# First full version of a metaformer block: row attention and a routed top-2 expert FFN in one raw Bass program with hand-placed semaphores

A Trainium2 kernel in raw Bass, reviewed for correctness before it was run.

## The reference

~~~python
import numpy as np
import jax
import jax.numpy as jnp
def _softmax(x, axis=-1):
    return jax.nn.softmax(x, axis=axis)
def _gelu(x):
    return jax.nn.gelu(x, approximate=True)
def _silu(x):
    return jax.nn.silu(x)
def _sigmoid(x):
    return jax.nn.sigmoid(x)
def _layernorm(x, axis=-1, eps=1e-05):
    m = jnp.mean(x, axis=axis, keepdims=True)
    v = jnp.var(x, axis=axis, keepdims=True)
    return (x - m) / jnp.sqrt(v + eps)
def _scatter_add(tgt, idx, src, axis=0):
    return tgt.at[idx].add(src)
def _segment_sum(src, seg, n):
    return jax.ops.segment_sum(src, seg, n)
kernel_name = 'mk_metaformer_d1_conv_nchw512_r4_29a44b'
def setup_inputs(seed: int=0):
    np.random.seed(seed)
    _w = jnp.asarray
    def _rec_inputs():
        import jax
        import jax.numpy as jnp
        _gk = jax.random.key(seed)
        x = -0.0003482 + 1 * jax.random.normal(jax.random.fold_in(_gk, 1), (4, 128, 24, 24), jnp.float32)
        return x
    x = _rec_inputs()
    def _L0_conv_setup():
        import jax, jax.numpy as jnp
        import numpy as np
        HEADS = 8
        DIM = 128
        SCALE = (DIM // HEADS) ** (-0.5)
        key = jax.random.key(seed)
        k1, k2, k3, k4 = jax.random.split(key, 4)
        B, C, H, W = (4, DIM, 24, 24)
        x = jax.random.normal(k1, (B, C, H, W), dtype=jnp.float32)
        w_qkv = jax.random.normal(k2, (3 * DIM, DIM), dtype=jnp.float32) * DIM ** (-0.5)
        w_out = jax.random.normal(k3, (DIM, DIM), dtype=jnp.float32) * DIM ** (-0.5)
        b_out = jax.random.normal(k4, (DIM,), dtype=jnp.float32) * 0.01
        return {'x': x, 'w_qkv': w_qkv, 'w_out': w_out, 'b_out': b_out}
    _L0_conv_all = _L0_conv_setup()
    _L0_conv_in = {k: v for k, v in _L0_conv_all.items() if k in ('w_qkv', 'w_out', 'b_out')}
    del _L0_conv_all
    def _L0_ffn_setup():
        import jax, jax.numpy as jnp
        import numpy as np
        K = 2
        key = jax.random.key(seed)
        k1, k2, k3, k4 = jax.random.split(key, 4)
        B, L, D, H, E = (8, 256, 128, 256, 16)
        x = jax.random.normal(k1, (B, L, D), dtype=jnp.float32)
        W_gate = jax.random.normal(k2, (D, E), dtype=jnp.float32) * 0.02
        W1 = jax.random.normal(k3, (E, D, H), dtype=jnp.float32) * 0.02
        W2 = jax.random.normal(k4, (E, H, D), dtype=jnp.float32) * 0.02
        return {'x': x, 'W_gate': W_gate, 'W1': W1, 'W2': W2}
    _L0_ffn_all = _L0_ffn_setup()
    _L0_ffn_in = {k: v for k, v in _L0_ffn_all.items() if k in ('W_gate', 'W1', 'W2')}
    del _L0_ffn_all
    return {'x': x, 'L0_conv_w_qkv': _L0_conv_in['w_qkv'], 'L0_conv_w_out': _L0_conv_in['w_out'], 'L0_conv_b_out': _L0_conv_in['b_out'], 'L0_ffn_W_gate': _L0_ffn_in['W_gate'], 'L0_ffn_W1': _L0_ffn_in['W1'], 'L0_ffn_W2': _L0_ffn_in['W2']}
def reference(x, L0_conv_w_qkv, L0_conv_w_out, L0_conv_b_out, L0_ffn_W_gate, L0_ffn_W1, L0_ffn_W2):
    import jax
    import jax.numpy as jnp
    def _L0_conv_ref(x, w_qkv, w_out, b_out):
        import jax, jax.numpy as jnp
        import numpy as np
        HEADS = 8
        DIM = 128
        SCALE = (DIM // HEADS) ** (-0.5)
        b, c, h, w = x.shape
        heads = HEADS
        d = c // heads
        qkv = jnp.einsum('bchw,oc->bohw', x, w_qkv)
        qkv = qkv.reshape(b, 3, heads, d, h, w)
        qkv = jnp.transpose(qkv, (1, 0, 2, 4, 5, 3))
        q, k, v = (qkv[0], qkv[1], qkv[2])
        dots = jnp.einsum('bhxid,bhxjd->bhxij', q, k) * SCALE
        attn = jax.nn.softmax(dots, axis=-1)
        out = jnp.einsum('bhxij,bhxjd->bhxid', attn, v)
        out = jnp.transpose(out, (0, 1, 4, 2, 3)).reshape(b, heads * d, h, w)
        out = jnp.einsum('bchw,oc->bohw', out, w_out) + b_out[None, :, None, None]
        return out
    def _L0_ffn_ref(x, W_gate, W1, W2):
        import jax, jax.numpy as jnp
        import numpy as np
        K = 2
        B, L, D = x.shape
        E = W_gate.shape[1]
        xf = x.reshape(-1, D)
        T = xf.shape[0]
        probs = jax.nn.softmax(xf @ W_gate, axis=-1)
        top_g, top_i = jax.lax.top_k(probs, K)
        gates = jnp.zeros((T, E), dtype=x.dtype).at[jnp.arange(T)[:, None], top_i].set(top_g)
        def step(y, params):
            W1e, W2e, ge = params
            h = jax.nn.gelu(xf @ W1e, approximate=False)
            return (y + ge[:, None] * (h @ W2e), None)
        y0 = jnp.zeros((T, D), dtype=x.dtype)
        y, _ = jax.lax.scan(step, y0, (W1, W2, gates.T))
        return y.reshape(B, L, D)
    def _gn(v, G=32, eps=1e-05):
        B_, C_, H_, W_ = v.shape
        g = v.reshape(B_, G, C_ // G, H_, W_)
        m = jnp.mean(g, axis=(2, 3, 4), keepdims=True)
        s = jnp.var(g, axis=(2, 3, 4), keepdims=True)
        return ((g - m) / jnp.sqrt(s + eps)).reshape(v.shape)
    def _ln_c(v, eps=1e-06):
        m = jnp.mean(v, axis=1, keepdims=True)
        s = jnp.var(v, axis=1, keepdims=True)
        return (v - m) / jnp.sqrt(s + eps)
    def _ln_t(v, eps=1e-05):
        m = jnp.mean(v, axis=-1, keepdims=True)
        s = jnp.var(v, axis=-1, keepdims=True)
        return (v - m) / jnp.sqrt(s + eps)
    def _to_tokens(v):
        B_, C_, H_, W_ = v.shape
        return v.reshape(B_, C_, H_ * W_).transpose(0, 2, 1)
    def _from_tokens(t, like):
        B_, C_, H_, W_ = like.shape
        return t.transpose(0, 2, 1).reshape(B_, C_, H_, W_)
    x = x + _L0_conv_ref(_ln_c(x), L0_conv_w_qkv, L0_conv_w_out, L0_conv_b_out)
    t = _to_tokens(x)
    t = t + _L0_ffn_ref(_ln_t(t), L0_ffn_W_gate, L0_ffn_W1, L0_ffn_W2)
    x = _from_tokens(t, x)
    return x
_drawn_inputs = setup_inputs
def setup_inputs(seed=0):
    import zlib
    import numpy as np
    out = dict(_drawn_inputs(seed))
    spreads = {}
    factors = {'L0_conv_b_out': 5.786, 'L0_ffn_W_gate': 8.0, 'L0_ffn_W1': 8.0, 'L0_ffn_W2': 8.0}
    for name, (base, spread) in spreads.items():
        noise = np.random.default_rng([zlib.crc32(name.encode()), seed]).standard_normal(out[name].shape)
        drawn = base * np.exp(spread * noise) if base else spread * noise
        out[name] = jnp.asarray(drawn.astype(out[name].dtype))
    for name, factor in factors.items():
        out[name] = (out[name] * factor).astype(out[name].dtype)
    return out
~~~

## The kernel

A first version; none has passed the check yet.

The kernel runs channel LayerNorm, row-wise 8-head attention, output projection and residual over eight 288-token chunks, software-pipelined across PE, ACT, DVE and Pool with two-deep buffers. Each chunk also computes the token LayerNorm, the top-2 gates and a slot for every (token, choice), and scatters 132-wide rows into per-expert regions of a DRAM table. A tile table built from the expert counts then drives 52 tiles of 128 rows through dynamically addressed W1 and W2. Results are scattered back to one row per (choice, token), summed, transposed and added to the residual.

~~~python
from contextlib import ExitStack
import numpy as np
import concourse.bass as bass
from concourse import mybir
F32 = mybir.dt.float32
BF16 = mybir.dt.bfloat16
I32 = mybir.dt.int32
U32 = mybir.dt.uint32
ALU = mybir.AluOpType
ACT = mybir.ActivationFunctionType
AX = mybir.AxisListType
P = 128
B, C, H, W = 4, 128, 24, 24
HEADS = 8
HD = C // HEADS
SCALE = HD ** -0.5
E = 16
HID = 256
NHALF = HID // P
EPS_C = 1e-6
EPS_T = 1e-5
TOK = B * H * W
RG = 4
WP = 32
GT = RG * W
NG = 3
CT = NG * GT
CR = NG * RG
NCH = TOK // CT
HF = 2
HQ = HEADS // HF
NP = HEADS // 2
TOPK = 2
TS = 128
CAP = TOK + TS
RW = C + 4
ID, GATE = C, C + 1
NT = (TOPK * TOK + E * (TS - 1)) // TS + 1
AHEAD = 4
NTAB = NT + AHEAD
YROWS = TOPK * TOK
SKIP = 8192
def build(nc, x, w_qkv, w_out, b_out, w_gate, w1, w2, out):
    x_v = x.rearrange("b c h w -> c b (h w)")
    out_v = out.rearrange("b c h w -> c b (h w)")
    slots = nc.dram_tensor("slots", (E * CAP, RW), F32, kind="Internal").ap()
    y_rows = nc.dram_tensor("y_rows", (YROWS, C), F32, kind="Internal").ap()
    ctx = ExitStack()
    with ctx:
        def sb(name, shape, dt=F32):
            return ctx.enter_context(nc.sbuf_tensor(name, shape, dt))
        def sem(name):
            return ctx.enter_context(nc.semaphore(name))
        x_sb = sb("x_sb", [P, TOK])
        t_sb = sb("t_sb", [P, TOK])
        wqkv_sb = sb("wqkv_sb", [P, 3, C])
        wout_sb = sb("wout_sb", [P, C])
        wT = sb("wT", [P, 4, C])
        bo = sb("bo", [P, 1])
        wg = sb("wg", [P, E])
        wgc = sb("wgc", [P, E])
        w1_sb = sb("w1_sb", [P, E * HID])
        w2_sb = sb("w2_sb", [P, E * NHALF * C])
        ident = sb("ident", [P, P])
        cmat = sb("cmat", [P, P])
        avg = sb("avg", [P, P])
        tri = sb("tri", [GT, GT], BF16)
        ones = sb("ones", [GT, P], BF16)
        hmask = sb("hmask", [P, HEADS])
        kmask = sb("kmask", [P, HQ])
        hscale = sb("hscale", [P, HF, HQ])
        pmask = sb("pmask", [P, 2])
        iota_e = sb("iota_e", [P, E])
        ebase = sb("ebase", [P, E])
        ids = sb("ids", [GT, TOPK, NG])
        chunk_step = sb("chunk_step", [GT, TOPK, NG])
        carrier = sb("carrier", [1, 1])
        zero_c = sb("zero_c", [P, 1])
        eps_c = sb("eps_c", [P, 1])
        eps_t = sb("eps_t", [P, 1])
        lnv = sb("lnv", [P, CT])
        lnv2 = sb("lnv2", [GT, NG])
        pad_rows = sb("pad_rows", [P, RW])
        padid = sb("padid", [P, 1])
        sq = [sb(f"sq{i}", [P, CT]) for i in range(2)]
        rstd = sb("rstd", [P, CT])
        xn = [sb(f"xn{i}", [P, CR * WP]) for i in range(2)]
        qs = [sb(f"qs{i}", [P, CR * WP]) for i in range(2)]
        km = [sb(f"km{i}", [P, HQ, CT]) for i in range(2)]
        vs = [sb(f"vs{i}", [P, NG * C]) for i in range(2)]
        mx = sb("mx", [P, HF * NG * HQ])
        den = sb("den", [P, HF * NG * HQ])
        rden = sb("rden", [P, HF * NG * HQ])
        es = [sb(f"es{i}", [P, HF * NG * HQ, W]) for i in range(2)]
        ex = [sb(f"ex{i}", [P, HF * NG * HQ, WP]) for i in range(2)]
        exT = [sb(f"exT{i}", [P, HF * NG * HQ, WP]) for i in range(2)]
        av0 = sb("av0", [P, CT])
        o_sb = [sb(f"o_sb{i}", [P, CT]) for i in range(2)]
        tc = [sb(f"tc{i}", [P, CT]) for i in range(2)]
        bst = sb("bst", [GT, NG, 6])
        bmv = sb("bmv", [GT, NG, 2])
        rstd2 = sb("rstd2", [GT, NG])
        nmr = sb("nmr", [GT, NG])
        rows = [sb(f"rows{i}", [GT, TOPK, NG, RW]) for i in range(2)]
        lg = sb("lg", [GT, NG, E])
        m8 = sb("m8", [GT, NG, 8])
        i8 = sb("i8", [GT, NG, 8], U32)
        idx = sb("idx", [GT, TOPK, NG])
        nm0 = sb("nm0", [GT, NG])
        dm = sb("dm", [GT, NG])
        junk = sb("junk", [GT, NG, E])
        esum = sb("esum", [GT, NG])
        e2 = sb("e2", [GT, NG])
        oh = sb("oh", [GT, TOPK, NG * E])
        mt = sb("mt", [GT, NG, E], BF16)
        msum = sb("msum", [GT, E])
        macc = sb("macc", [GT, E])
        maccb = sb("maccb", [GT, E], BF16)
        posb = sb("posb", [GT, NG * E])
        prod = sb("prod", [GT, TOPK, NG * E])
        destf = sb("destf", [GT, TOPK * NG])
        dest = [sb(f"dest{i}", [GT, TOPK * NG], U32) for i in range(2)]
        rg = sb("rg", [GT, NG])
        iota_t = sb("iota_t", [P, NTAB])
        iota_p = sb("iota_p", [P, 1])
        cnt = sb("cnt", [P, E])
        nt_i = sb("nt_i", [P, E], I32)
        nt_f = sb("nt_f", [P, E])
        ct_f = sb("ct_f", [P, E])
        one_e = sb("one_e", [P, E])
        past = sb("past", [P, NTAB, E + 1])
        tw = sb("tw", [P, NTAB, E])
        first = sb("first", [P, NTAB])
        c_t = sb("c_t", [P, NTAB])
        e_t = sb("e_t", [P, NTAB])
        j128 = sb("j128", [P, NTAB])
        start = sb("start", [P, NTAB])
        skip = sb("skip", [P, NTAB])
        e_c = sb("e_c", [P, NTAB])
        rowoff = sb("rowoff", [P, NTAB], I32)
        woff = sb("woff", [P, NTAB], I32)
        xs = [sb(f"xs{i}", [P, RW]) for i in range(AHEAD)]
        xT = [sb(f"xT{i}", [P, TS]) for i in range(2)]
        h_sb = [sb(f"h_sb{i}", [P, HID]) for i in range(2)]
        hT = [sb(f"hT{i}", [P, HID]) for i in range(2)]
        y_sb = [sb(f"y_sb{i}", [P, C]) for i in range(AHEAD)]
        ret = [sb(f"ret{i}", [P, 1], U32) for i in range(AHEAD)]
        NY = TOK // P
        FB = 4
        YB = [(m, min(m + FB, NY)) for m in range(0, NY, FB)]
        yk = sb("yk", [P, TOPK, NY * C])
        ysum = sb("ysum", [P, NY * C])
        fin = x_sb
        ps = ctx.enter_context(nc.psum_tensor("ps", [P, 8 * 512], F32))
        def bank(i, n=512, p=P):
            return ps[0:p, i * 512:i * 512 + n]
        XC_K, VAR_Q, S0, AV0, V_B, PJ_B, TR_B, RT_B = 0, 1, 2, 4, 4, 5, 6, 7
        LG = ps[0:GT, RT_B * 512:RT_B * 512 + NG * E]
        POS = ps[0:GT, RT_B * 512 + 64:RT_B * 512 + 64 + NG * E]
        CNT = ps[0:P, RT_B * 512 + 128:RT_B * 512 + 128 + E]
        s_view = ps[:, S0 * 512:(S0 + 2) * 512].rearrange("p (f n) -> p f n", f=HF)[:, :, 0:NG * HQ * W] \
            .rearrange("p f (a j) -> p f a j", j=W)
        av_view = ps[:, AV0 * 512:(AV0 + 4) * 512].rearrange("p (r n) -> p r n", r=RG)[:, :, 0:2 * NG * W] \
            .rearrange("p r (a n) -> p r a n", a=2)
        s_cst = sem("s_cst")
        s_cstv = sem("s_cstv")
        s_carrier = sem("s_carrier")
        s_masks = sem("s_masks")
        s_xin = [sem(f"s_xin{i}") for i in range(2)]
        s_win = sem("s_win")
        s_w1 = sem("s_w1")
        s_w2 = sem("s_w2")
        s_pre = sem("s_pre")
        s_wtp = sem("s_wtp")
        s_wt = sem("s_wt")
        s_v = sem("s_v")
        s_xc = sem("s_xc")
        s_sq = sem("s_sq")
        s_var = sem("s_var")
        s_xn = sem("s_xn")
        s_qp = sem("s_qp")
        s_kp = sem("s_kp")
        s_q = sem("s_q")
        s_km = sem("s_km")
        s_vp = sem("s_vp")
        s_vs = sem("s_vs")
        s_s = sem("s_s")
        s_sub = sem("s_sub")
        s_e = sem("s_e")
        s_et = sem("s_et")
        s_av = sem("s_av")
        s_av0 = sem("s_av0")
        s_o = sem("s_o")
        s_pj = sem("s_pj")
        s_t = sem("s_t")
        s_tcp = sem("s_tcp")
        s_tr = sem("s_tr")
        s_lg = sem("s_lg")
        s_st = sem("s_st")
        s_rows = sem("s_rows")
        s_m0 = sem("s_m0")
        s_mt = sem("s_mt")
        s_gx = sem("s_gx")
        s_pos = sem("s_pos")
        s_pb = sem("s_pb")
        s_macc = sem("s_macc")
        s_meta = sem("s_meta")
        s_scat = [sem(f"s_scat{i}") for i in range(2)]
        s_cnt = sem("s_cnt")
        s_tab = sem("s_tab")
        s_ld = [sem(f"s_ld{i}") for i in range(AHEAD)]
        s_trx = sem("s_trx")
        s_xT = sem("s_xT")
        s_h = sem("s_h")
        s_g = sem("s_g")
        s_th = sem("s_th")
        s_hT = sem("s_hT")
        s_yp = sem("s_yp")
        s_y = sem("s_y")
        s_ret = sem("s_ret")
        s_ysc = [sem(f"s_ysc{i}") for i in range(AHEAD)]
        s_yk = [sem(f"s_yk{i}") for i in range(len(YB))]
        s_ys = sem("s_ys")
        s_yt = sem("s_yt")
        s_fin = sem("s_fin")
        s_out = sem("s_out")
        s_rs, s_mx, s_den, s_rden, s_nrm, s_bst, s_bmv, s_rs2, s_lgs, s_m8, s_i8, s_idx, s_oh, s_ms, s_ma, \
            s_pr, s_df, s_rg, s_ids, s_lnv, s_lnv2 = [sem(f"s_{k}") for k in (
                "rs", "mx", "den", "rden", "nrm", "bst", "bmv", "rs2", "lgs", "m8", "i8", "idx", "oh", "ms",
                "ma", "pr", "df", "rg", "ids", "lnv", "lnv2")]
        NCST = 12
        TPI = 2
        FPI = AHEAD
        block = ctx.enter_context(nc.Block())
        @block.sync
        def _(sp):
            sp.dma_start(wqkv_sb[:, :, :], w_qkv.rearrange("(a o) c -> o a c", a=3)).then_inc(s_win, 16)
            sp.dma_start(x_sb[:, 0:TOK // B], x_v[:, 0, :]).then_inc(s_xin[0], 16)
            sp.dma_start(wout_sb[:, :], w_out).then_inc(s_win, 16)
            sp.dma_start(bo[:, :], b_out.rearrange("(c a) -> c a", a=1)).then_inc(s_win, 16)
            sp.dma_start(wg[:, :], w_gate).then_inc(s_win, 16)
            sp.dma_start(x_sb[:, TOK // B:].rearrange("c (b n) -> c b n", b=B - 1),
                         x_v[:, 1:, :]).then_inc(s_xin[1], 16)
            sp.wait_ge(s_cstv, 2)
            sp.dma_start(slots.rearrange("(e p) w -> p e w", e=E)[0:TS, :, :],
                         pad_rows[:, :].unsqueeze(1).broadcast_to([P, E, RW])).then_inc(s_pre, 16)
            sp.wait_ge(s_tab, 1)
            sp.wait_ge(s_pre, 16)
            sp.wait_ge(s_scat[0], 16 * TOPK * NG * NCH // 2)
            sp.wait_ge(s_scat[1], 16 * TOPK * NG * NCH // 2)
            for u in range(AHEAD):
                off = sp.value_load(rowoff[0:1, u:u + 1], min_val=0, max_val=E * CAP - TS)
                sp.dma_start(xs[u][:, :], slots[bass.DynSlice(off, TS), :]).then_inc(s_ld[u], 16)
            with sp.Fori(0, NT // FPI) as i:
                for u in range(FPI):
                    t = i * FPI + u
                    off = sp.value_load(rowoff[0:1, bass.DynSlice(t + AHEAD, 1)], min_val=0, max_val=E * CAP - TS)
                    sp.wait_ge(s_trx, t + 1)
                    sp.wait_ge(s_ret, t + 1)
                    sp.wait_ge(s_y, t + 1)
                    sp.dma_start(xs[u][:, :], slots[bass.DynSlice(off, TS), :]).then_inc(s_ld[u], 16)
            for u in range(AHEAD):
                sp.wait_ge(s_ysc[u], 16 * (NT // FPI))
                sp.wait_ge(s_ld[u], 16 * (NT // FPI + 1))
            y_v = y_rows.rearrange("(k n p) d -> p k n d", k=TOPK, p=P)
            for b, (n0, n1) in enumerate(YB):
                for k in range(TOPK):
                    sp.dma_start(yk[:, k, n0 * C:n1 * C].rearrange("p (n d) -> p n d", d=C),
                                 y_v[:, k, n0:n1, :]).then_inc(s_yk[b], 16)
            for b in range(B):
                sp.wait_ge(s_fin, -(-(b + 1) * (TOK // B) // (FB * P)))
                sp.dma_start(out_v[:, b, :], fin[:, b * (TOK // B):(b + 1) * (TOK // B)]).then_inc(s_out, 16)
            sp.wait_ge(s_out, 16 * B)
        @block.gpsimd
        def _(pool):
            g = nc.gpsimd
            g.memset(chunk_step[:, :, :], float(CT))
            g.memset(ident[:, :], 0.0).then_inc(s_cst, 1)
            g.memset(tri[:, :], 0.0).then_inc(s_cst, 1)
            g.memset(hmask[:, :], 1.0).then_inc(s_cst, 1)
            pool.wait_ge(s_cst, 3)
            g.affine_select(out=ident[:, :], in_=ident[:, :], compare_op=ALU.not_equal, fill=1.0,
                            base=0, pattern=[[-1, P]], channel_multiplier=1).then_inc(s_cst, 1)
            g.affine_select(out=tri[:, :], in_=tri[:, :], compare_op=ALU.is_ge, fill=1.0,
                            base=0, pattern=[[-1, GT]], channel_multiplier=1).then_inc(s_cst, 1)
            g.affine_select(out=hmask[:, :], in_=hmask[:, :], compare_op=ALU.is_ge, fill=0.0,
                            base=0, pattern=[[-HD, HEADS]], channel_multiplier=1).then_inc(s_cst, 1)
            pool.wait_ge(s_cst, 6)
            g.affine_select(out=hmask[:, :], in_=hmask[:, :], compare_op=ALU.is_ge, fill=0.0,
                            base=HD - 1, pattern=[[HD, HEADS]], channel_multiplier=-1).then_inc(s_cst, 1)
            exact = dict(allow_small_or_imprecise_dtypes=True)
            g.iota(iota_e[:, :], pattern=[[1, E]], base=0, channel_multiplier=0, **exact).then_inc(s_cst, 1)
            g.iota(ebase[:, :], pattern=[[CAP, E]], base=0, channel_multiplier=0, **exact).then_inc(s_cst, 1)
            g.iota(ids[:, :, :], pattern=[[TOK, TOPK], [GT, NG]], base=0, channel_multiplier=1,
                   **exact).then_inc(s_cst, 1)
            g.iota(iota_t[:, :], pattern=[[1, NTAB]], base=0, channel_multiplier=0, **exact).then_inc(s_cst, 1)
            g.iota(iota_p[:, :], pattern=[[0, 1]], base=0, channel_multiplier=1, **exact).then_inc(s_cst, 1)
            pool.wait_ge(s_pre, 16)
            with pool.Fori(0, NCH // TPI) as i:
                for c in range(TPI):
                    n = i * TPI + c
                    pool.wait_ge(s_rows, n + 1)
                    pool.wait_ge(s_meta, n + 1)
                    g.tensor_tensor(ids[:, :, :], ids[:, :, :], chunk_step[:, :, :], ALU.add).then_inc(s_ids, 1)
                    for k in range(TOPK):
                        for gr in range(NG):
                            g.indirect_dma_start(
                                out=slots[:, :],
                                out_offset=bass.IndirectOffsetOnAxis(
                                    ap=dest[c][:, k * NG + gr:k * NG + gr + 1], axis=0),
                                in_=rows[c][:, k, gr, :], in_offset=None).then_inc(s_scat[c], 16)
            with pool.Fori(0, NT // FPI) as i:
                for u in range(FPI):
                    t = i * FPI + u
                    pool.wait_ge(s_y, t + 1)
                    pool.wait_ge(s_ret, t + 1)
                    pool.wait_ge(s_carrier, t)
                    g.tensor_tensor(carrier[:, :], zero_c[0:1, :], zero_c[0:1, :], ALU.add).then_inc(s_carrier, 1)
                    g.indirect_dma_start(
                        out=y_rows[:, :],
                        out_offset=bass.IndirectOffsetOnAxis(ap=ret[u][:, 0:1], axis=0),
                        in_=y_sb[u][:, :], in_offset=None,
                        bounds_check=YROWS - 1, oob_is_err=False).then_inc(s_ysc[u], 16)
        @block.scalar
        def _(act):
            a = nc.scalar
            act.dma_start(w1_sb[:, :].rearrange("d (e h) -> d e h", e=E),
                          w1.rearrange("e d h -> d e h")).then_inc(s_w1, 16)
            act.dma_start(w2_sb[:, :].rearrange("p (e f d) -> p e f d", e=E, f=NHALF),
                          w2.rearrange("e (f p) d -> p e f d", f=NHALF)).then_inc(s_w2, 16)
            act.preload_act_table_set("natural_log_exp_and_others")
            act.wait_ge(s_cst, NCST)
            act.wait_ge(s_wtp, 1)
            a.activation(wT[:, :, :], bank(1).rearrange("p (a c) -> p a c", a=4), ACT.Copy).then_inc(s_wt, 1)
            act.wait_ge(s_wtp, 2)
            a.activation(wgc[:, :], bank(0, E), ACT.Copy).then_inc(s_wt, 1)
            def norm_q_k_v(n, c):
                act.wait_ge(s_km, n)
                act.wait_ge(s_xc, n + 1)
                a.activation(sq[c][:, :], bank(XC_K, CT), ACT.Square).then_inc(s_sq, 1)
            def channel_rstd(n):
                act.wait_ge(s_var, n + 1)
                act.wait_ge(s_xn, n)
                a.activation(lnv[:, :], bank(VAR_Q, CT), ACT.Ln, bias=eps_c[:, 0:1]).then_inc(s_lnv, 1)
                act.wait_ge(s_lnv, n + 1)
                a.activation(rstd[:, :], lnv[:, :], ACT.Exp, scale=-0.5).then_inc(s_rs, 1)
            def token_rstd(n):
                act.wait_ge(s_bmv, n + 1)
                a.activation(lnv2[:, :], bmv[:, :, 1], ACT.Ln, bias=eps_t[0:GT, 0:1]).then_inc(s_lnv2, 1)
                act.wait_ge(s_lnv2, n + 1)
                a.activation(rstd2[:, :], lnv2[:, :], ACT.Exp, scale=-0.5).then_inc(s_rs2, 1)
            def masked_keys(n, c):
                act.wait_ge(s_kp, n + 1)
                for hq in range(HQ):
                    last = a.activation(km[c][:, hq, :], bank(XC_K, CT), ACT.Identity,
                                        bias=zero_c[:, 0:1], scale=kmask[:, hq:hq + 1])
                last.then_inc(s_km, 1)
            def values(n, c):
                act.wait_ge(s_vp, n + 1)
                a.activation(vs[c][:, :], bank(V_B, NG * C), ACT.Copy).then_inc(s_vs, 1)
            def exps(n, c):
                act.wait_ge(s_sub, n + 1)
                a.activation(ex[c][:, :, 0:W], es[c][:, :, :], ACT.Exp).then_inc(s_e, 1)
            def first_heads(n, c):
                act.wait_ge(s_av, n + 1)
                a.activation(av0[:, :].rearrange("p (r n) -> p r n", r=RG), av_view[:, :, 0, :], ACT.Identity,
                             bias=zero_c[:, 0:1], scale=pmask[:, 0:1]).then_inc(s_av0, 1)
            def keep_t(n, c):
                act.wait_ge(s_t, n + 1)
                a.activation(t_sb[:, bass.ds(n * CT, CT)], tc[c][:, :], ACT.Copy).then_inc(s_tcp, 1)
            def normed_rows(n, c, done):
                act.wait_ge(s_st, n + 1)
                act.wait_ge(s_scat[c], done)
                for k in range(TOPK):
                    for gr in range(NG):
                        last = a.activation(rows[c][:, k, gr, 0:C],
                                            ps[0:GT, TR_B * 512 + gr * P:TR_B * 512 + gr * P + C], ACT.Identity,
                                            bias=nmr[:, gr:gr + 1], scale=rstd2[:, gr:gr + 1])
                last.then_inc(s_rows, 1)
            def gate_exps(n, c):
                act.wait_ge(s_m0, n + 1)
                for gr in range(NG):
                    a.activation(junk[:, gr, :], lg[:, gr, :], ACT.Exp, bias=nm0[:, gr:gr + 1],
                                 accum_out=esum[:, gr:gr + 1])
                a.activation(e2[:, :], dm[:, :], ACT.Exp).then_inc(s_gx, 1)
            def chunk(n, c, done, more):
                o = 1 - c
                if more:
                    norm_q_k_v(n + 1, o)
                    channel_rstd(n + 1)
                first_heads(n, c)
                if more:
                    masked_keys(n + 1, o)
                keep_t(n, c)
                token_rstd(n)
                if more:
                    values(n + 1, o)
                normed_rows(n, c, done)
                if more:
                    exps(n + 1, o)
                gate_exps(n, c)
            act.wait_ge(s_cstv, 2)
            norm_q_k_v(0, 0)
            channel_rstd(0)
            masked_keys(0, 0)
            values(0, 0)
            exps(0, 0)
            with act.Fori(0, NCH // TPI - 1) as i:
                for c in range(TPI):
                    chunk(i * TPI + c, c, i * (16 * TOPK * NG), True)
            for c in range(TPI):
                chunk(NCH - TPI + c, c, 16 * TOPK * NG * (NCH // TPI - 1), c + 1 < TPI)
            def take_xT(t, q):
                act.wait_ge(s_trx, t + 1)
                if not isinstance(t, int) or t >= 2:
                    act.wait_ge(s_h, t - 1)
                a.activation(xT[q][:, :], bank(q, TS), ACT.Copy).then_inc(s_xT, 1)
            def gelu(t, q):
                act.wait_ge(s_h, t + 1)
                if not isinstance(t, int) or t >= 2:
                    act.wait_ge(s_th, t - 1)
                a.activation(h_sb[q][:, :], bank(2 + q, HID), ACT.Gelu).then_inc(s_g, 1)
            take_xT(0, 0)
            take_xT(1, 1)
            gelu(0, 0)
            with act.Fori(0, NT // FPI) as i:
                for u in range(FPI):
                    t = i * FPI + u
                    take_xT(t + 2, u % 2)
                    act.wait_ge(s_h, t + 2)
                    act.wait_ge(s_th, t)
                    a.activation(h_sb[(u + 1) % 2][:, :], bank(2 + (u + 1) % 2, HID), ACT.Gelu).then_inc(s_g, 1)
        @block.vector
        def _(dve):
            v = nc.vector
            v.memset(zero_c[:, :], 0.0)
            v.memset(eps_c[:, :], EPS_C)
            v.memset(eps_t[:, :], EPS_T)
            v.memset(pad_rows[:, :], 0.0).then_inc(s_cstv, 1)
            dve.wait_ge(s_cstv, 1)
            v.memset(pad_rows[:, ID:ID + 1].bitcast(I32), SKIP)
            v.memset(avg[:, :], 1.0 / C)
            v.memset(ones[:, :], 1.0)
            v.memset(one_e[:, :], 1.0)
            v.memset(macc[:, :], 0.0)
            v.memset(maccb[:, :], 0.0)
            v.memset(past[:, :, 0:1], 1.0)
            for c in range(2):
                v.memset(xn[c][:, :], 0.0)
                v.memset(qs[c][:, :], 0.0)
                v.memset(ex[c][:, :, :], 0.0)
                v.memset(rows[c][:, :, :, C:], 0.0)
            dve.wait_ge(s_cst, NCST)
            for f in range(HF):
                v.tensor_scalar(hscale[:, f, :], hmask[:, f * HQ:(f + 1) * HQ], SCALE, None,
                                ALU.mult).then_inc(s_masks, 1)
            v.tensor_reduce(pmask[:, :], hmask[:, :].rearrange("c (p a) -> c a p", a=2), AX.X,
                            ALU.add).then_inc(s_masks, 1)
            dve.wait_ge(s_masks, 3)
            v.tensor_tensor(kmask[:, :], hscale[:, 0, :], hscale[:, 1, :], ALU.add)
            v.tensor_scalar(cmat[:, :], ident[:, :], -1.0 / C, None, ALU.add).then_inc(s_cstv, 1)
            def layer_norm(n, c):
                dve.wait_ge(s_rs, n + 1)
                v.tensor_tensor(xn[c][:, :].rearrange("p (a w) -> p a w", w=WP)[:, :, 0:W],
                                bank(XC_K, CT).rearrange("p (a w) -> p a w", w=W),
                                rstd[:, :].rearrange("p (a w) -> p a w", w=W), ALU.mult).then_inc(s_xn, 1)
            def queries(n, c):
                dve.wait_ge(s_qp, n + 1)
                v.tensor_copy(qs[c][:, :].rearrange("p (a w) -> p a w", w=WP)[:, :, 0:W],
                              bank(VAR_Q, CT).rearrange("p (a w) -> p a w", w=W)).then_inc(s_q, 1)
            NS = HF * NG * HQ
            def row_max(n, c):
                dve.wait_ge(s_s, n + 1)
                v.tensor_reduce(mx[:, :].rearrange("p (f a) -> p f a", f=HF), s_view, AX.X,
                                ALU.max).then_inc(s_mx, 1)
                dve.wait_ge(s_mx, n + 1)
                v.tensor_tensor(es[c][:, :, :].rearrange("p (f a) j -> p f a j", f=HF), s_view,
                                mx[:, :].rearrange("p (f a) -> p f a", f=HF).unsqueeze(3)
                                .broadcast_to([P, HF, NG * HQ, W]), ALU.subtract).then_inc(s_sub, 1)
            def row_sum(n, c):
                dve.wait_ge(s_e, n + 1)
                v.tensor_reduce(den[:, :], ex[c][:, :, 0:W], AX.X, ALU.add).then_inc(s_den, 1)
            def normalise(n, c):
                dve.wait_ge(s_den, n + 1)
                v.reciprocal(rden[:, :], den[:, :]).then_inc(s_rden, 1)
            def spread(n, c):
                dve.wait_ge(s_rden, n + 1)
                v.tensor_tensor(ex[c][:, :, 0:W], ex[c][:, :, 0:W],
                                rden[:, :].unsqueeze(2).broadcast_to([P, NS, W]), ALU.mult).then_inc(s_nrm, 1)
                dve.wait_ge(s_nrm, n + 1)
                v.transpose(exT[c][:, :, :].rearrange("p a w -> p (a w)"),
                            ex[c][:, :, :].rearrange("p a w -> p (a w)")).then_inc(s_et, 1)
            def attn_out(n, c):
                dve.wait_ge(s_av0, n + 1)
                v.scalar_tensor_tensor(o_sb[c][:, :].rearrange("p (r n) -> p r n", r=RG), av_view[:, :, 1, :],
                                       pmask[:, 1:2], av0[:, :].rearrange("p (r n) -> p r n", r=RG),
                                       ALU.mult, ALU.add).then_inc(s_o, 1)
            def residual(n, c):
                dve.wait_ge(s_pj, n + 1)
                v.scalar_tensor_tensor(tc[c][:, :], bank(PJ_B, CT), bo[:, 0:1], x_sb[:, bass.ds(n * CT, CT)],
                                       ALU.add, ALU.add).then_inc(s_t, 1)
            def token_stats(n, c):
                dve.wait_ge(s_tr, n + 1)
                for gr in range(NG):
                    last = v.bn_stats(bst[:, gr, :], ps[0:GT, TR_B * 512 + gr * P:TR_B * 512 + gr * P + C])
                last.then_inc(s_bst, 1)
                dve.wait_ge(s_win, 64)
                dve.wait_ge(s_bst, n + 1)
                dve.wait_ge(s_rows, n)
                for gr in range(NG):
                    last = v.bn_aggr(bmv[:, gr, :], bst[:, gr, :])
                last.then_inc(s_bmv, 1)
                dve.wait_ge(s_bmv, n + 1)
                dve.wait_ge(s_rs2, n + 1)
                v.scalar_tensor_tensor(nmr[:, :], bmv[:, :, 0], -1.0, rstd2[:, :], ALU.mult,
                                       ALU.mult).then_inc(s_st, 1)
            def top2(n, c):
                dve.wait_ge(s_lg, n + 1)
                dve.wait_ge(s_gx, n)
                v.tensor_tensor(lg[:, :, :], LG.rearrange("p (g e) -> p g e", g=NG),
                                rstd2[:, :].unsqueeze(2).broadcast_to([GT, NG, E]), ALU.mult).then_inc(s_lgs, 1)
                dve.wait_ge(s_win, 64)
                dve.wait_ge(s_lgs, n + 1)
                for gr in range(NG):
                    last = v.max(m8[:, gr, :], lg[:, gr, :])
                last.then_inc(s_m8, 1)
                dve.wait_ge(s_win, 64)
                dve.wait_ge(s_m8, n + 1)
                for gr in range(NG):
                    last = v.max_index(i8[:, gr, :], m8[:, gr, :], lg[:, gr, :])
                last.then_inc(s_i8, 1)
                v.tensor_tensor(dm[:, :], m8[:, :, 1], m8[:, :, 0], ALU.subtract)
                v.tensor_scalar(nm0[:, :], m8[:, :, 0], -1.0, None, ALU.mult).then_inc(s_m0, 1)
                dve.wait_ge(s_i8, n + 1)
                v.tensor_copy(idx[:, :, :], i8[:, :, 0:TOPK].rearrange("p g k -> p k g")).then_inc(s_idx, 1)
                dve.wait_ge(s_idx, n + 1)
                v.tensor_tensor(oh[:, :, :].rearrange("p k (g e) -> p (k g) e", e=E),
                                iota_e[0:GT, :].unsqueeze(1).broadcast_to([GT, TOPK * NG, E]),
                                idx[:, :, :].rearrange("p k g -> p (k g)").unsqueeze(2)
                                .broadcast_to([GT, TOPK * NG, E]), ALU.is_equal).then_inc(s_oh, 1)
                dve.wait_ge(s_oh, n + 1)
                v.tensor_tensor(mt[:, :, :].rearrange("p g e -> p (g e)"), oh[:, 0, :], oh[:, 1, :],
                                ALU.add).then_inc(s_mt, 1)
            def slot_rows(n, c, done):
                dve.wait_ge(s_mt, n + 1)
                v.tensor_reduce(msum[:, :], mt[:, :, :].rearrange("p g e -> p e g"), AX.X,
                                ALU.add).then_inc(s_ms, 1)
                dve.wait_ge(s_pos, n + 1)
                v.tensor_tensor(posb[:, :].rearrange("p (g e) -> p g e", g=NG),
                                POS.rearrange("p (g e) -> p g e", g=NG),
                                ebase[0:GT, :].unsqueeze(1).broadcast_to([GT, NG, E]), ALU.add).then_inc(s_pb, 1)
                dve.wait_ge(s_ms, n + 1)
                v.tensor_tensor(macc[:, :], macc[:, :], msum[:, :], ALU.add).then_inc(s_ma, 1)
                dve.wait_ge(s_pb, n + 1)
                v.tensor_tensor(prod[:, :, :], oh[:, :, :], posb[:, :].unsqueeze(1)
                                .broadcast_to([GT, TOPK, NG * E]), ALU.mult).then_inc(s_pr, 1)
                dve.wait_ge(s_ma, n + 1)
                v.tensor_copy(maccb[:, :], macc[:, :]).then_inc(s_macc, 1)
                dve.wait_ge(s_pr, n + 1)
                v.tensor_reduce(destf[:, :], prod[:, :, :].rearrange("p k (g e) -> p (k g) e", e=E), AX.X,
                                ALU.add).then_inc(s_df, 1)
                dve.wait_ge(s_gx, n + 1)
                v.reciprocal(rg[:, :], esum[:, :]).then_inc(s_rg, 1)
                dve.wait_ge(s_scat[c], done)
                dve.wait_ge(s_df, n + 1)
                v.tensor_copy(dest[c][:, :], destf[:, :])
                dve.wait_ge(s_ids, n)
                v.tensor_copy(rows[c][:, :, :, ID].bitcast(U32), ids[:, :, :])
                dve.wait_ge(s_rg, n + 1)
                v.tensor_copy(rows[c][:, 0, :, GATE], rg[:, :])
                v.tensor_tensor(rows[c][:, 1, :, GATE], rg[:, :], e2[:, :], ALU.mult).then_inc(s_meta, 1)
            def chunk(n, c, done, more):
                o = 1 - c
                if more:
                    layer_norm(n + 1, o)
                attn_out(n, c)
                if more:
                    queries(n + 1, o)
                residual(n, c)
                token_stats(n, c)
                if more:
                    row_max(n + 1, o)
                top2(n, c)
                if more:
                    row_sum(n + 1, o)
                    normalise(n + 1, o)
                    spread(n + 1, o)
                slot_rows(n, c, done)
            dve.wait_ge(s_win, 64)
            layer_norm(0, 0)
            queries(0, 0)
            row_max(0, 0)
            row_sum(0, 0)
            normalise(0, 0)
            spread(0, 0)
            with dve.Fori(0, NCH // TPI - 1) as i:
                for c in range(TPI):
                    chunk(i * TPI + c, c, i * (16 * TOPK * NG), True)
            for c in range(TPI):
                chunk(NCH - TPI + c, c, 16 * TOPK * NG * (NCH // TPI - 1), c + 1 < TPI)
            step = [0]
            def then(ins):
                step[0] += 1
                ins.then_inc(s_v, 1)
                dve.wait_ge(s_v, step[0])
            dve.wait_ge(s_cnt, 1)
            then(v.tensor_copy(cnt[:, :], CNT))
            then(v.tensor_scalar(nt_i[:, :], cnt[:, :], float(TS - 1), None, ALU.add))
            then(v.tensor_scalar(nt_i[:, :], nt_i[:, :], TS.bit_length() - 1, None, ALU.logical_shift_right))
            then(v.tensor_copy(nt_f[:, :], nt_i[:, :]))
            then(v.tensor_tensor_scan(ct_f[:, :], one_e[:, :], nt_f[:, :], 0.0, ALU.mult, ALU.add))
            shape = [P, NTAB, E]
            then(v.tensor_tensor(past[:, :, 1:E + 1], iota_t[:, :].unsqueeze(2).broadcast_to(shape),
                                 ct_f[:, :].unsqueeze(1).broadcast_to(shape), ALU.is_ge))
            then(v.tensor_reduce(e_t[:, :], past[:, :, 1:E + 1], AX.X, ALU.add))
            then(v.tensor_tensor(tw[:, :, :], past[:, :, 1:E + 1], nt_f[:, :].unsqueeze(1).broadcast_to(shape),
                                 ALU.mult))
            then(v.tensor_reduce(first[:, :], tw[:, :, :], AX.X, ALU.add))
            then(v.tensor_tensor(tw[:, :, :], past[:, :, 0:E], past[:, :, 1:E + 1], ALU.subtract))
            then(v.tensor_tensor(tw[:, :, :], tw[:, :, :], cnt[:, :].unsqueeze(1).broadcast_to(shape), ALU.mult))
            then(v.tensor_reduce(c_t[:, :], tw[:, :, :], AX.X, ALU.add))
            then(v.tensor_tensor(j128[:, :], iota_t[:, :], first[:, :], ALU.subtract))
            then(v.tensor_scalar(j128[:, :], j128[:, :], float(TS), None, ALU.mult))
            then(v.scalar_tensor_tensor(start[:, :], c_t[:, :], -float(TS), j128[:, :], ALU.add, ALU.min))
            then(v.tensor_scalar(start[:, :], start[:, :], 0.0, None, ALU.max))
            then(v.tensor_scalar(skip[:, :], e_t[:, :], float(E), float(TS), ALU.is_equal, ALU.mult))
            then(v.tensor_tensor(skip[:, :], skip[:, :], j128[:, :], ALU.add))
            then(v.tensor_tensor(skip[:, :], skip[:, :], start[:, :], ALU.subtract))
            then(v.tensor_scalar(skip[:, :], skip[:, :], iota_p[:, 0:1], float(SKIP), ALU.is_gt, ALU.mult))
            then(v.tensor_scalar(e_c[:, :], e_t[:, :], float(E - 1), None, ALU.min))
            v.tensor_scalar(woff[:, :], e_c[:, :], float(HID), None, ALU.mult)
            v.scalar_tensor_tensor(rowoff[:, :], e_c[:, :], float(CAP), start[:, :], ALU.mult,
                                   ALU.add).then_inc(s_tab, 1)
            with dve.Fori(0, NT // FPI) as i:
                for u in range(FPI):
                    t = i * FPI + u
                    dve.wait_ge(s_ld[u], i * 16 + 16)
                    dve.wait_ge(s_ysc[u], i * 16)
                    v.tensor_tensor(ret[u][:, :], xs[u][:, ID:ID + 1].bitcast(U32), skip[:, bass.ds(t, 1)],
                                    ALU.add).then_inc(s_ret, 1)
                    dve.wait_ge(s_th, t + 1)
                    v.tensor_copy(hT[u % 2][:, :], bank(4 + u % 2, HID)).then_inc(s_hT, 1)
                    dve.wait_ge(s_yp, t + 1)
                    v.tensor_scalar(y_sb[u][:, :], bank(6 + u % 2, C), xs[u][:, GATE:GATE + 1], None,
                                    ALU.mult).then_inc(s_y, 1)
            for b, (n0, n1) in enumerate(YB):
                dve.wait_ge(s_yk[b], 16 * TOPK)
                v.tensor_tensor(ysum[:, n0 * C:n1 * C], yk[:, 0, n0 * C:n1 * C], yk[:, 1, n0 * C:n1 * C],
                                ALU.add).then_inc(s_ys, 1)
            for b, (n0, n1) in enumerate(YB):
                dve.wait_ge(s_yt, b + 1)
                v.tensor_tensor(fin[:, n0 * P:n1 * P], ps[:, n0 * P:n1 * P], t_sb[:, n0 * P:n1 * P],
                                ALU.add).then_inc(s_fin, 1)
        @block.tensor
        def _(pe):
            mm = nc.tensor.matmul
            pe.wait_ge(s_cst, NCST)
            pe.wait_ge(s_win, 64)
            for k in range(3):
                nc.tensor.transpose(ps[:, 512 + k * C:512 + (k + 1) * C], wqkv_sb[:, k, :], ident[:, :])
            nc.tensor.transpose(ps[:, 512 + 3 * C:512 + 4 * C], wout_sb[:, :], ident[:, :]).then_inc(s_wtp, 1)
            pe.wait_ge(s_cstv, 2)
            mm(bank(0, E), cmat[:, :], wg[:, :], start=True, stop=True).then_inc(s_wtp, 1)
            pe.wait_ge(s_wt, 2)
            pe.wait_ge(s_xin[0], 16)
            def centre(n):
                pe.wait_ge(s_km, n)
                mm(bank(XC_K, CT), cmat[:, :], x_sb[:, bass.ds(n * CT, CT)], start=True,
                   stop=True).then_inc(s_xc, 1)
            def variance(n, c):
                pe.wait_ge(s_sq, n + 1)
                pe.wait_ge(s_q, n)
                mm(bank(VAR_Q, CT), avg[:, :], sq[c][:, :], start=True, stop=True).then_inc(s_var, 1)
            def project(n, c):
                pe.wait_ge(s_xn, n + 1)
                xr = xn[c][:, :].rearrange("p (a w) -> p a w", w=WP)[:, :, 0:W]
                mm(bank(VAR_Q, CT), wT[:, 0, :], xr, start=True, stop=True).then_inc(s_qp, 1)
                mm(bank(XC_K, CT), wT[:, 1, :], xr, start=True, stop=True).then_inc(s_kp, 1)
            def value_rows(n, c):
                pe.wait_ge(s_o, n)
                for gr in range(NG):
                    last = mm(ps[:, V_B * 512 + gr * C:V_B * 512 + (gr + 1) * C], xn[c][:, gr * P:(gr + 1) * P],
                              wT[:, 2, :], start=True, stop=True)
                last.then_inc(s_vp, 1)
            def scores(n, c):
                pe.wait_ge(s_wt, 2)
                pe.wait_ge(s_q, n + 1)
                pe.wait_ge(s_km, n + 1)
                pe.wait_ge(s_sub, n)
                for gr in range(NG):
                    for r in range(RG):
                        row = gr * RG + r
                        for f in range(HF):
                            col = (S0 + f) * 512 + gr * HQ * W
                            last = mm(ps[r * 32:(r + 1) * 32, col:col + HQ * W],
                                      qs[c][f * 64:(f + 1) * 64, row * WP:(row + 1) * WP],
                                      km[c][f * 64:(f + 1) * 64, :, row * W:(row + 1) * W],
                                      start=True, stop=True)
                last.then_inc(s_s, 1)
            def attend(n, c):
                pe.wait_ge(s_wt, 2)
                pe.wait_ge(s_et, n + 1)
                pe.wait_ge(s_vs, n + 1)
                pe.wait_ge(s_t, n)
                pe.wait_ge(s_rows, n)
                pe.wait_ge(s_pb, n)
                for gr in range(NG):
                    for p in range(NP):
                        for r in range(RG):
                            a0 = (2 * p // HQ) * NG * HQ + gr * HQ + 2 * p % HQ
                            out_ap = av_view[p * 32:(p + 1) * 32, r, :, gr * W:(gr + 1) * W]
                            last = mm(out_ap,
                                      vs[c][r * 32:(r + 1) * 32, gr * C + p * 32:gr * C + (p + 1) * 32],
                                      exT[c][r * 32:(r + 1) * 32, a0:a0 + 2, 0:W], start=True, stop=True)
                last.then_inc(s_av, 1)
            def out_proj(n, c):
                pe.wait_ge(s_o, n + 1)
                mm(bank(PJ_B, CT), wT[:, 3, :],
                   o_sb[c][:, :].rearrange("p (r g i) -> p g r i", r=RG, g=NG), start=True, stop=True).then_inc(s_pj, 1)
            def token_major(n, c):
                pe.wait_ge(s_t, n + 1)
                for gr in range(NG):
                    last = nc.tensor.transpose(ps[0:GT, TR_B * 512 + gr * P:TR_B * 512 + gr * P + C],
                                               tc[c][:, gr * GT:(gr + 1) * GT], ident[:, :])
                last.then_inc(s_tr, 1)
                for gr in range(NG):
                    last = mm(LG[:, gr * E:(gr + 1) * E], tc[c][:, gr * GT:(gr + 1) * GT], wgc[:, :],
                              start=True, stop=True)
                last.then_inc(s_lg, 1)
            def places(n):
                pe.wait_ge(s_macc, n)
                pe.wait_ge(s_mt, n + 1)
                for gr in range(NG):
                    col = POS[:, gr * E:(gr + 1) * E]
                    mm(col, ones[:, 0:GT], maccb[:, :], start=True, stop=False)
                    for before in range(gr):
                        mm(col, ones[:, 0:GT], mt[:, before, :], start=False, stop=False)
                    last = mm(col, tri[:, :], mt[:, gr, :], start=False, stop=True)
                last.then_inc(s_pos, 1)
            def chunk(n, c, more):
                o = 1 - c
                if more:
                    centre(n + 1)
                attend(n, c)
                if more:
                    variance(n + 1, o)
                    project(n + 1, o)
                out_proj(n, c)
                if more:
                    value_rows(n + 1, o)
                token_major(n, c)
                if more:
                    scores(n + 1, o)
                places(n)
            centre(0)
            variance(0, 0)
            project(0, 0)
            value_rows(0, 0)
            scores(0, 0)
            pe.wait_ge(s_xin[1], 16)
            with pe.Fori(0, NCH // TPI - 1) as i:
                for c in range(TPI):
                    chunk(i * TPI + c, c, True)
            for c in range(TPI):
                chunk(NCH - TPI + c, c, c + 1 < TPI)
            pe.wait_ge(s_macc, NCH)
            mm(CNT, ones[:, :], maccb[:, :], start=True, stop=True).then_inc(s_cnt, 1)
            pe.wait_ge(s_tab, 1)
            pe.wait_ge(s_w1, 16)
            pe.wait_ge(s_w2, 16)
            def rows_T(u, q):
                nc.tensor.transpose(bank(q, TS), xs[u][:, 0:C], ident[:, :]).then_inc(s_trx, 1)
            pe.wait_ge(s_ld[0], 16)
            rows_T(0, 0)
            pe.wait_ge(s_ld[1], 16)
            rows_T(1, 1)
            wo = pe.value_load(woff[0:1, 0:1], min_val=0, max_val=(E - 1) * HID)
            pe.wait_ge(s_xT, 1)
            mm(bank(2, HID), xT[0][:, :], w1_sb[:, bass.ds(wo, HID)], start=True, stop=True).then_inc(s_h, 1)
            with pe.Fori(0, NT // FPI) as i:
                for u in range(FPI):
                    t = i * FPI + u
                    q, o = u % 2, (u + 1) % 2
                    w_now = pe.value_load(woff[0:1, bass.ds(t, 1)], min_val=0, max_val=(E - 1) * HID)
                    w_next = pe.value_load(woff[0:1, bass.ds(t + 1, 1)], min_val=0, max_val=(E - 1) * HID)
                    pe.wait_ge(s_ld[(u + 2) % AHEAD], i * 16 + 16 * (1 + (u + 2) // AHEAD))
                    pe.wait_ge(s_xT, t + 1)
                    rows_T((u + 2) % AHEAD, q)
                    pe.wait_ge(s_g, t + 1)
                    pe.wait_ge(s_hT, t)
                    for f in range(NHALF):
                        last = nc.tensor.transpose(ps[:, (4 + q) * 512 + f * P:(4 + q) * 512 + (f + 1) * P],
                                                   h_sb[q][:, f * P:(f + 1) * P], ident[:, :])
                    last.then_inc(s_th, 1)
                    pe.wait_ge(s_xT, t + 2)
                    mm(bank(2 + o, HID), xT[o][:, :], w1_sb[:, bass.ds(w_next, HID)], start=True,
                       stop=True).then_inc(s_h, 1)
                    pe.wait_ge(s_hT, t + 1)
                    pe.wait_ge(s_y, t)
                    for f in range(NHALF):
                        last = mm(bank(6 + q, C), hT[q][:, f * P:(f + 1) * P],
                                  w2_sb[:, bass.ds(w_now + f * C, C)], start=(f == 0), stop=(f == NHALF - 1))
                    last.then_inc(s_yp, 1)
            pe.wait_ge(s_y, NT)
            pe.wait_ge(s_g, NT + 1)
            pe.wait_ge(s_xT, NT + 2)
            for b, (n0, n1) in enumerate(YB):
                pe.wait_ge(s_ys, b + 1)
                for m in range(n0, n1):
                    last = nc.tensor.transpose(ps[:, m * P:(m + 1) * P], ysum[:, m * C:(m + 1) * C], ident[:, :])
                last.then_inc(s_yt, 1)
_INS = ["x", "L0_conv_w_qkv", "L0_conv_w_out", "L0_conv_b_out", "L0_ffn_W_gate", "L0_ffn_W1", "L0_ffn_W2"]
def kernel(**inputs):
    import concourse.bacc as bacc
    from concourse.bass_utils import run_bass_kernel_spmd
    nc = bacc.Bacc("TRN2", target_bir_lowering=False, num_devices=1)
    arrays, args = {}, []
    for name in _INS:
        a = np.ascontiguousarray(inputs[name])
        arrays[f"in_{name}"] = a
        args.append(nc.dram_tensor(f"in_{name}", a.shape, mybir.dt.from_np(a.dtype), kind="ExternalInput").ap())
    out = nc.dram_tensor("out_x", (B, C, H, W), F32, kind="ExternalOutput").ap()
    build(nc, *args, out)
    r = run_bass_kernel_spmd(nc, [arrays], core_ids=[0])
    return r.results[0]["out_x"]
~~~

## The check

The check is the build for the chip, then a run in the instruction-level simulator with its race detector on. The run must end, and the outputs must be finite and agree with the reference within bounds. The ways it can end:

A. it passes
B. a data race: two accesses to the same memory (SBUF, PSUM or DRAM) that nothing orders, a PSUM bank conflict among them
C. a semaphore race: a wait that different increments can meet, or an increment or clear that is not ordered with a wait and can change what the wait sees
D. deadlock or hang: instructions wait on each other for ever, whether the build finds the cycle, the simulator stops, or the run times out
E. NaN or inf turns up in an output or on the way
F. wrong values: finite, but they differ from the reference by more than the check allows
G. a read of memory that was never written or still holds another tile's data, or an access out of bounds
H. the build refuses the kernel: no space, an operand or instruction that the hardware rules do not allow, or a check of the builder such as low-precision accumulation
I. the chip stops the program with an error

## The review, before the run

**PSUM banks, attention.** All eight banks are shared between uses.
- Bank 0: `centre(n+1)` waits `s_km` n+1. The K matmul waits `s_xn`, which follows both the Square and the layer_norm reads.
- Bank 1: `variance` waits `s_q`, and Q waits `s_xn`, which follows Ln.
- Banks 2-3: `scores` waits `s_sub`.
- Banks 4-7: `attend(n)` waits `s_vs` n+1, `s_t` n, `s_rows` n and `s_pb` n. These cover the V, projection, transpose and logits/positions readers.
- `out_proj` and `value_rows` wait `s_o`, after both av readers. The ACT av read is ordered before the DVE one by `s_av0`.
- Row tiles go to separate banks: f picks bank 2+f and r picks bank 4+r. The Trainium skill's PSUM page forbids two row tiles in one bank × quadrant at once, so this is right.

**Written bits.** `places` runs its three groups in bank 7 one after another, each opened by `start=True`, so no open group is cleared.

**Same-engine dependencies on DVE.** The Trainium skill's VectorE page says the pipeline drain does not protect a read after a write. Each RAW has a wait: `s_mx`, `s_den`, `s_rden`, `s_nrm`, `s_bst`, `s_bmv`, `s_lgs`, `s_m8`, `s_i8`, `s_idx`, `s_oh`, `s_mt`, `s_ms`, `s_ma`, `s_pb`, `s_pr`, `s_df`, `s_rg`. The tile table waits after each step but the last two through `then`. The initial memsets precede `dve.wait_ge(s_masks, 3)`.

**Double buffers.** `xn`, `qs`, `km`, `vs` and `exT` are rewritten only after a PE increment from the next chunk. `rows` and `dest` wait `s_scat[c]` at 96·i. Six scatters of 16 make exactly 96, and no later scatter can have been issued by then. SP's final wait is 384 per buffer.

**Cycles.** Taking PE, ACT and DVE chunk bodies in order, every wait is met by an earlier item. For example, `places(n)` needs `s_mt` from `top2(n)`, which needs `s_lg` and the previous `s_gx`.

**FFN counts.**
- 52 tiles in 13 trips. Loads reach t=55, and NTAB is 56.
- `s_ld[u]` ends at 16·14 and `s_ysc[u]` at 16·13.
- `s_xT` ends at 54 = NT+2 and `s_g` at 53 = NT+1, as PE's closing waits expect.
- PE's wait for tile t+2, `i * 16 + 16 * (1 + (u + 2) // AHEAD)`, gives 32 for u=2, i=0, the second load of `xs[0]`.
- SP reloads `xs[u]` only after `s_trx`, `s_ret` and `s_y` reach t+1.
- `y_sb` and `ret` wait for the scatter four tiles back.

**Tiles and uninitialised rows.** At most (4608+16·127)/128, rounded down to 51, tiles are real. An expert with fewer than 128 rows reads pad rows with ID 8192, beyond `YROWS - 1`. A last partial tile starts at count−128, and its repeated rows get +8192. A dummy tile has `e_t` = 16, so skip ≥ 128 on all partitions. Each of the 4608 `y_rows` rows is written exactly once.

**Padding.** Columns 24-31 of `xn`, `qs` and `ex` are zeroed once and never rewritten. Padded queries give finite softmax rows that are not used.

**Numerics.** Counts per partition are at most 24, exact in bf16, and slots up to 38911 are exact in fp32. LayerNorm centring through `cmat`, the eps values, unrenormalised gates and exact Gelu match the reference. A near tie in the top-2 could flip a token, but fp32 error makes that unlikely.

**Output.** `s_fin` thresholds are 2, 3, 4, 5. Each final transpose batch fills one bank. SBUF use is roughly 160 KiB of about 208.

**Least trust.** The indirect scatters into `slots` and `y_rows` run several at once. They are disjoint by index, but a detector that takes `out=slots[:, :]` as a whole-tensor write would see unordered writes. Second is what the builder accepts: mixed U32/F32 `tensor_tensor` for `ret`, and fp32 matmuls on 64×32 and 32×32 tiles. Neither shows a rule broken in the code.

Chances: A 0.60, B 0.12, C 0.03, D 0.04, E 0.02, F 0.06, G 0.04, H 0.08, I 0.01.

Forecast: A.

## The result

The version passed the check.

## Why

The run shown is a single pass with no variant runs. What follows is therefore a reading of the code, and the slips described are not run.

**PSUM bank 7 between chunks.** `attend(n)` writes banks 4 to 7 (`AV0` = 4, one bank per r). On PE it comes after `places(n-1)` and `centre(n+1)`. DVE reads positions from bank 7 in `slot_rows(n-1)`. `pe.wait_ge(s_pb, n)` puts that read before the write.
- Neighbouring waits do not cover it. `s_et` reaches n+1 in `spread(n)`, which DVE runs before `slot_rows(n-1)`.
- `s_rows` at n is already implied: on ACT `normed_rows(n-1)` precedes `exps(n)`, which feeds `spread(n)`.
- Dropping `s_pb` would let PE write a bank that DVE is still reading.

**Row tiles.** `scores` sends the two 64-row halves to banks `S0 + f`. `attend` sends its four 32-row tiles to four banks. No two row tiles write one bank × quadrant. Packing the r axis into one bank would have broken that.

**Scatter completions.** `s_scat` is split by buffer. Each chunk adds 6 × 16 = 96, so the wait `i * (16 * TOPK * NG)` is exact. Pool cannot issue the next six on that semaphore until `s_rows` and `s_meta` for the later chunk arrive. One semaphore for both buffers would let completions of the other buffer help meet the wait.

**Token ids.** Pool adds 288 to `ids` in place. DVE reads them after `dve.wait_ge(s_ids, n)`, and Pool adds only after `s_meta` n+1. Both sides are needed: without the first, a chunk could carry old ids; without the second, an add could land under the read.

**Row buffers of the FFN.** `xs[u]` has three uses: the PE transpose, the ID read and the GATE read. SP waits `s_trx`, `s_ret` and `s_y`, each at t+1. `s_y` is the latest of these. Waiting on the transpose alone would let the load overwrite GATE before the final scale.

**Ends of the pipeline.** NT = 6640 // 128 + 1 = 52, which is 13 trips of four. PE runs two transposes and one W1 matmul ahead, so the totals are 54 for `s_xT` and 53 for `s_g`. Loads reach tile 55, and NTAB = 56 covers them. A table of NT entries would be read past its end.

**Rows that must not count.**
- At most 51 tiles are real. A dummy tile gives e_t = 16 and start = 0, so its skip value is at least 128 and exceeds every `iota_p`. All its indices get 8192 added.
- A partial last tile of an expert with at least 128 rows starts at count − 128. Exactly the repeated partitions are pushed out of bounds.
- An expert with fewer than 128 rows relies on the pad rows. `pool.wait_ge(s_pre, 16)` puts those before any scatter. They hold 8192, above `YROWS - 1` = 4607.
- Hence every slot row read was written, and each `y_rows` row is written once.

**Padding of 24 to 32.** The padded columns of `xn` and `ex` are zeroed once and never rewritten. The 32-deep contraction in `attend` therefore adds zeros for j = 24 to 31. Without those memsets `value_rows` (through `xn`) and the DVE transpose (through `ex`) would read memory that was never written.

**Not settled.** The pass shows that the builder took the mixed U32/F32 add for `ret` and that the detector raised no race on indirect scatters that no wait separates. It does not show how the detector models a scatter's destination. It shows one draw of inputs, and no margin on near ties in the top-2.

## On a chip

The skill page "ScalarE: Activation LUTs" gives measured `exp` errors of up to 165 ULP. Whether such errors stay inside the bounds, or flip a near tie in the top-2, is open for a chip. Nothing shown covers a chip run of the scatter with `oob_is_err=False`, on which every padded, repeated and dummy row relies.

## The review in hindsight

The forecast was right. What carried it was naming, for the attention banks and several of the two-deep buffers, the wait that covers the last reader, and then counting the ends: 96 per scatter semaphore and trip, 54 and 53 for the run-ahead, 55 against `NTAB`.

There is one small flaw. "Each final transpose batch fills one bank" holds for four of the five batches. The last has 18 − 16 = 2 tiles and fills half a bank, which is harmless. For `attend`, the review lists `s_vs`, `s_t`, `s_rows` and `s_pb` as equals, and rightly finds the readers covered. Tracing the order within ACT and DVE would have added that `s_vs`, `s_rows` and `s_t` are already implied by `s_et`, while `s_pb` is not; `s_pb` deserved the scrutiny.

The place named as least trusted, overlapping scatters declared on `out=slots[:, :]`, was left as a doubt with 0.12 on B. The indices are disjoint by construction, and the check raised no race there. The doubt about how the detector models such writes could not be closed from the code alone.

## What to carry to other kernels

When PSUM banks are shared between phases, list every reader of a bank before its next writer and ask which of the writer's waits comes after each reader in that reader's own engine order; a reader that a single wait covers, with no other wait implying it, is the place to look first. Give each in-flight buffer its own DMA semaphore, as the skill page "DMA: Bandwidth & Descriptors" advises, and check that no later DMA on it can be issued before the wait. In a pipeline that runs ahead, count the last trip: table length, loads and closing waits must all include the extra tiles.
